# A change to a kernel

A Trainium2 kernel in Tile for eight cores. Each change is traced through the code before it is run; then its result is given, and at the end why.

## The inputs

From the reference program:

~~~python
kernel_name = 'mk_seq_preln_d1_jaxref_r4_c894bc'
~~~

The reference program's inputs, by name, type and shape, before any split over the cores:

~~~text
L0_attn_x: bfloat16 [4, 2048, 256]
L0_attn_wq: bfloat16 [256, 256]
L0_attn_bq: bfloat16 [256]
L0_attn_wk: bfloat16 [256, 256]
L0_attn_bk: bfloat16 [256]
L0_attn_wv: bfloat16 [256, 256]
L0_attn_bv: bfloat16 [256]
L0_attn_wo: bfloat16 [256, 256]
L0_attn_bo: bfloat16 [256]
L0_ffn_Wg: bfloat16 [8, 256, 256]
L0_ffn_Wu: bfloat16 [8, 256, 256]
L0_ffn_Wd: bfloat16 [8, 256, 256]
L0_ffn_Wr: bfloat16 [256, 8]
L0_ffn_temperature: bfloat16 [1]
~~~

## The kernel

This version passes the check below.

~~~python
from concourse import bass, mybir
F32 = mybir.dt.float32
BF16 = mybir.dt.bfloat16
I32 = mybir.dt.int32
ALU = mybir.AluOpType
ACTF = mybir.ActivationFunctionType
ENG = mybir.EngineType
GOLDEN_CENTER = 0.36787944117144233
GOLDEN_LOWER = 0.5 - 0.28768207245178085
GOLDEN_UPPER = 0.5
def input_shard_spec():
    return {"L0_attn_x": (("core_a", "core_b"), None, None)}
MANUAL = {ENG.PE, ENG.DVE, ENG.Activation, ENG.Pool}
class Kern:
    CHUNKS = ((0, 256), (256, 256), (512, 256), (768, 128), (896, 128))
    WARM = 10
    KEEP = 800
    SPILL = 5
    LAG = 2
    def __init__(self, tc, ins, outs):
        self.tc, self.nc = tc, tc.nc
        self.ins, self.out = ins, outs[0]
        self.qa, self.qb, self.due = [], [], []
        self.cols, self.gu = 0, 0
        self.late, self.tiny, self.qd, self.scalers, self.downs = [], [], [], [], 0
    def setup(self):
        nc, tc, ins = self.nc, self.tc, self.ins
        cp = self.const
        x = ins["L0_attn_x"]
        g = nc.gpsimd
        self.pid = nc.partition_id()
        self.par = self.pid % 2
        def load(name, shape, src, eng=None):
            t = cp.tile(shape, BF16, name=name)
            (eng or nc.sync).dma_start(out=t[:], in_=src)
            return t
        w2 = lambda n: ins["L0_attn_" + n][:, :].rearrange("(k p) n -> p k n", p=128)
        row = lambda n: ins["L0_attn_" + n][:].rearrange("(o n) -> o n", o=1)
        xin = lambda c: x[0, 512 * c:512 * (c + 1), :].rearrange("(j p) d -> p j d", p=128)
        xs0 = cp.tile([128, 4, 256], BF16, name="x0")
        for h, e in ((0, nc.sync), (1, nc.scalar)):
            e.dma_start(out=xs0[:, 2 * h:2 * h + 2, :], in_=xin(0)[:, 2 * h:2 * h + 2, :])
        self.x_sb = [xs0]
        self.wraw, self.brow = {}, {}
        self.wraw["wk"] = load("wk", [128, 2, 256], w2("wk"), nc.scalar)
        self.wraw["wq"] = load("wq", [128, 2, 256], w2("wq"), nc.sync)
        self.brow["bk"] = load("bk", [1, 256], row("bk"))
        self.brow["bq"] = load("bq", [1, 256], row("bq"))
        self.wraw["wv"] = load("wv", [128, 2, 256], w2("wv"), nc.sync)
        self.bvb = load("bvb", [128, 256], ins["L0_attn_bv"][:].partition_broadcast(128))
        for c in (1, 2, 3):
            self.x_sb.append(load(f"x{c}", [128, 4, 256], xin(c)))
        self.bob = load("bob", [128, 256], ins["L0_attn_bo"][:].partition_broadcast(128))
        self.tb = load("tb", [128, 1], ins["L0_ffn_temperature"][:].partition_broadcast(128))
        self.xo = cp.tile([128, 8, 256], BF16, name="xo")
        for i in range(8):
            nc.sync.dma_start(out=self.xo[:, i, :], in_=x[0, bass.ds(self.par + 256 * i, 128, step=2), :])
        self.wo = load("wo", [128, 2, 256], w2("wo"))
        self.wr = load("wr", [128, 2, 8], ins["L0_ffn_Wr"][:, :].rearrange("(k p) n -> p k n", p=128))
        self.wg = cp.tile([128, 8, 2, 256], BF16, name="wg")
        self.wu = cp.tile([128, 8, 2, 256], BF16, name="wu")
        self.wd = cp.tile([128, 8, 2, 256], BF16, name="wd")
        for e2 in range(4):
            for t, n in ((self.wg, "Wg"), (self.wu, "Wu"), (self.wd, "Wd")):
                nc.sync.dma_start(out=t[:, 2 * e2:2 * e2 + 2, :, :],
                                  in_=ins["L0_ffn_" + n][2 * e2:2 * e2 + 2, :, :].rearrange("e (k p) n -> p e k n", p=128))
        self.ident = cp.tile([128, 128], BF16, name="ident")
        g.memset(self.ident[:], 1.0)
        g.affine_select(out=self.ident[:], in_=self.ident[:], compare_op=ALU.is_equal, fill=0.0,
                        base=0, pattern=[[-1, 128]], channel_multiplier=1)
        self.mhalf = cp.tile([128, 4], F32, name="mhalf")
        g.memset(self.mhalf[:], -0.5)
        one = cp.tile([1, 1], BF16, name="one")
        nc.vector.memset(one[:], 1.0)
        z = self.zero = cp.tile([128, 512], BF16, name="zero")
        nc.vector.memset(z[:].bitcast(I32), 0)
        w = self.psd.tile([128, 2, 256], F32, name="pd")
        for _ in range(self.WARM):
            self.mm(w[:].rearrange("p a b -> p (a b)"), self.ident[:], z[:], True, True)
        act = cp.tile([1, 1], F32, name="act")
        nc.scalar.activation(out=act[:], in_=one[:], func=ACTF.Exp)
        self.wpad, self.bias = {}, {}
        brow = {}
        for n in ("wk", "wq"):
            w = cp.tile([128, 2, 16, 32], BF16, name=n + "p")
            (nc.vector if n == "wk" else g).memset(w[:].bitcast(I32), 0)
            self.wpad[n] = w
        for n in ("bk", "bq"):
            b = cp.tile([1, 16, 32], BF16, name=n + "p")
            g.memset(b[:].bitcast(I32), 0)
            brow[n] = b
        for n in ("wk", "wq"):
            nc.scalar.copy(self.wpad[n][:, :, :, 0:16], self.wraw[n][:].rearrange("p k (h i) -> p k h i", i=16))
        pt = self.ps.tile([128, 512], F32, name="pbias", tag="gu")
        for m, n in enumerate(("bk", "bq")):
            nc.scalar.copy(brow[n][:, :, 0:16], self.brow[n][:].rearrange("p (h i) -> p h i", i=16))
            bf = brow[n][:].rearrange("p h i -> p (h i)")
            for q in range(4):
                nc.tensor.matmul(pt[:, 4 * m + q:4 * m + q + 1], bf[:, 128 * q:128 * (q + 1)], one[:], start=True, stop=True)
            for k in range(2):
                nc.tensor.matmul(pt[:, 8 + 2 * m + k:9 + 2 * m + k], self.brow[n][:, 128 * k:128 * (k + 1)], one[:], start=True, stop=True)
        bs = cp.tile([128, 12], F32, name="bs")
        nc.scalar.copy(bs[:], pt[:, 0:12])
        self.bias = {"bk": bs[:, 0:4], "bq": bs[:, 4:8], "uk": bs[:, 8:10], "uq": bs[:, 10:12]}
    def init_v(self, c):
        self.nc.gpsimd.memset(self.V[c][:].bitcast(I32)[:, :, :, 8:16], 0x3F803F80)
    def init_kq(self, c):
        for q in range(4):
            self.nc.gpsimd.memset(self.QT[q][c][:].bitcast(I32), 0)
            self.nc.gpsimd.memset(self.KT[q][c][:].bitcast(I32), 0)
    def setup_mask(self):
        nc, cp = self.nc, self.const
        g = nc.gpsimd
        it = cp.tile([128, 64], I32, name="it")
        g.iota(it[:], pattern=[[2, 64]], base=0, channel_multiplier=-1)
        two = cp.tile([128, 2], F32, name="two")
        g.memset(two[:, 0:1], 0.0)
        g.memset(two[:, 1:2], 1.0)
        parf = cp.tile([128, 1], F32, name="parf")
        g.tensor_copy(parf[:], two[:, bass.ds(nc.gpsimd.partition_id() % 2, 1)])
        itf = cp.tile([128, 64], F32, name="itf")
        g.tensor_copy(itf[:], it[:])
        self.mask = cp.tile([128, 1, 1, 64], BF16, name="mask")
        g.tensor_scalar(out=self.mask[:, 0, 0, :], in0=itf[:], scalar1=parf[:, 0:1], scalar2=0.0, op0=ALU.add, op1=ALU.is_ge)
    def bias_xo(self, i):
        self.nc.gpsimd.tensor_add(self.xo[:, i, :], self.xo[:, i, :], self.bob[:])
    def setup3(self):
        nc, cp = self.nc, self.const
        tf = cp.tile([128, 1], F32, name="tf")
        tb = self.tb
        nc.vector.tensor_copy(tf[:], tb[:])
        self.tinv = cp.tile([128, 1], F32, name="tinv")
        nc.vector.reciprocal(self.tinv[:], tf[:])
        nc.vector.tensor_scalar(out=self.tinv[:], in0=self.tinv[:], scalar1=0.5, scalar2=None, op0=ALU.mult)
    def ln_stats(self, src, n, name):
        nc, wp = self.nc, self.small
        st = wp.tile([128, n, 6], F32, name=name + "st")
        mv = wp.tile([128, n, 2], F32, name=name + "mv")
        for j in range(n):
            nc.vector.bn_stats(out=st[:, j, :], in_=src(j))
        for j in range(n):
            nc.vector.bn_aggr(out=mv[:, j, :], in_=st[:, j, :])
        v = wp.tile([128, n], F32, name=name + "v")
        nc.gpsimd.tensor_scalar(out=v[:], in0=mv[:, :, 1], scalar1=1.0, scalar2=1e-5, op0=ALU.mult, op1=ALU.add)
        r = wp.tile([128, n], F32, name=name + "r")
        nc.gpsimd.tensor_tensor(out=r[:], in0=v[:], in1=self.mhalf[:, 0:n], op=ALU.pow)
        return mv, r
    def mm(self, out, lhsT, rhs, start, stop, **kw):
        m = lhsT.shape[-1]
        for r in range(0, m, 32):
            self.nc.tensor.matmul(out[r:r + 32], lhsT[:, r:r + 32], rhs, start=start, stop=stop, **kw)
        self.cols += rhs.free_size()
    def tr(self, out, in_):
        for r in range(0, in_.shape[-1], 32):
            self.nc.tensor.transpose(out[r:r + 32], in_[:, r:r + 32], self.ident[:])
        self.cols += 128
    def ln_apply(self, src, dst, mv, r, n):
        for j in range(n):
            self.nc.vector.tensor_scalar(out=dst[:, j, :], in0=src(j), scalar1=mv[:, j, 0:1], scalar2=r[:, j:j + 1],
                                         op0=ALU.subtract, op1=ALU.mult)
    def proj0(self):
        nc = self.nc
        x = self.x_sb[0]
        xn = self.work.tile([128, 4, 256], BF16, name="xn")
        st = [self.ln_stats(lambda j: x[:, 2 * h + j, :], 2, "l1") for h in range(2)]
        pts = [self.ps.tile([128, 2, 256], BF16, name="ptr", tag="gu") for h in range(2)]
        for h in range(2):
            mv, r = st[h]
            self.ln_apply(lambda j: x[:, 2 * h + j, :], xn[:, 2 * h:2 * h + 2], mv, r, 2)
            for t in range(2):
                for k in range(2):
                    self.tr(pts[h][:, k, 128 * t:128 * (t + 1)], xn[:, 2 * h + t, 128 * k:128 * (k + 1)])
        nc.scalar.copy(self.xnT[0][:, :, 0:256], pts[0][:])
        nc.vector.tensor_copy(self.xnT[0][:, :, 256:512], pts[1][:])
        wk = self.wpad["wk"][:].rearrange("p k h i -> p k (h i)")
        wq = self.wpad["wq"][:].rearrange("p k h i -> p k (h i)")
        def kq_k(g, eng):
            pk = self.ps.tile([128, 512], F32, name="pk", tag="gu")
            for k in range(2):
                self.mm(pk, wk[:, k, 128 * g:128 * (g + 1)], self.xnT[0][:, k, :], k == 0, k == 1)
            if eng is nc.scalar:
                nc.scalar.activation(out=self.KT[g][0][:], in_=pk[:], func=ACTF.Identity, bias=self.bias["bk"][:, g:g + 1], scale=1.0)
            else:
                nc.vector.tensor_scalar(out=self.KT[g][0][:], in0=pk[:], scalar1=self.bias["bk"][:, g:g + 1], scalar2=None, op0=ALU.add)
        def kq_q(g):
            pq = self.ps.tile([128, 256], F32, name="pq", tag="gu")
            for k in range(2):
                nc.tensor.matmul(pq[:], wq[:, k, 128 * g:128 * (g + 1)], self.xnT[0][:, k, bass.ds(self.par, 256, step=2)], start=(k == 0), stop=(k == 1))
            nc.vector.tensor_scalar(out=self.QT[g][0][:], in0=pq[:], scalar1=self.bias["bq"][:, g:g + 1], scalar2=None, op0=ALU.add)
        kq_k(0, nc.scalar)
        kq_q(0)
        V = self.v_pieces(0)
        return [lambda: kq_k(1, nc.vector), lambda: kq_q(1), V[0], V[1],
                lambda: kq_k(2, nc.vector), lambda: kq_q(2), lambda: kq_k(3, nc.vector), lambda: kq_q(3)]
    def v_pieces(self, c):
        nc = self.nc
        def p_v(h):
            def f():
                pv = self.ps.tile([128, 2, 256], F32, name="pv", tag="gu")
                for jj in range(2):
                    j = 2 * h + jj
                    for k in range(2):
                        self.mm(pv[:, jj, :], self.xnT[c][:, k, 128 * j:128 * (j + 1)], self.wraw["wv"][:, k, :], k == 0, k == 1)
                nc.vector.tensor_tensor(out=self.V[c][:, 2 * h:2 * h + 2, :, 0:16], in0=pv[:].rearrange("p j (h i) -> p j h i", i=16),
                                        in1=self.bvb[:].rearrange("p (o h i) -> p o h i", o=1, i=16).to_broadcast([128, 2, 16, 16]), op=ALU.add)
            return f
        return [p_v(0), p_v(1)]
    def ln_pieces(self, c):
        x = self.x_sb[c]
        st = {}
        def p_st():
            st["mv"], st["r"] = self.ln_stats(lambda j: x[:, j, :], 4, "l1")
        def p_ln():
            self.xn[c] = self.work.tile([128, 4, 256], BF16, name="xn")
            self.ln_apply(lambda j: x[:, j, :], self.xn[c], st["mv"], st["r"], 4)
        return p_st, p_ln
    def proj_pieces(self, c):
        nc = self.nc
        def p_tr():
            xn = self.xn[c]
            pt = self.ps.tile([128, 2, 512], BF16, name="ptr", tag="gu")
            for j in range(4):
                for k in range(2):
                    self.tr(pt[:, k, 128 * j:128 * (j + 1)], xn[:, j, 128 * k:128 * (k + 1)])
            nc.vector.tensor_copy(self.xnT[c][:], pt[:])
        def spread(dst, src, h):
            for g in range(2):
                for r in range(4):
                    nc.sync.dma_start(out=dst[2 * h + g][c][32 * r:32 * r + 16, :], in_=src[64 * g + 16 * r:64 * g + 16 * r + 16, :])
        def p_k(h):
            def f():
                pk = self.ps.tile([128, 512], F32, name="pk", tag="gu")
                for k in range(2):
                    self.mm(pk, self.wraw["wk"][:, k, 128 * h:128 * (h + 1)], self.xnT[c][:, k, :], k == 0, k == 1)
                ku = self.work.tile([128, 512], BF16, name="ku")
                nc.vector.tensor_scalar(out=ku[:], in0=pk[:], scalar1=self.bias["uk"][:, h:h + 1], scalar2=None, op0=ALU.add)
                spread(self.KT, ku, h)
            return f
        def p_q(h):
            def f():
                pq = self.ps.tile([128, 256], F32, name="pq", tag="gu")
                for k in range(2):
                    nc.tensor.matmul(pq[:], self.wraw["wq"][:, k, 128 * h:128 * (h + 1)], self.xnT[c][:, k, bass.ds(self.par, 256, step=2)], start=(k == 0), stop=(k == 1))
                qu = self.work.tile([128, 256], BF16, name="qu")
                nc.vector.tensor_scalar(out=qu[:], in0=pq[:], scalar1=self.bias["uq"][:, h:h + 1], scalar2=None, op0=ALU.add)
                spread(self.QT, qu, h)
            return f
        return [p_tr, p_k(0), p_q(0), p_k(1), p_q(1)] + self.v_pieces(c)
    def pairs(self, q0, n):
        d = q0 // 64
        full = lambda js, col: [(j, 0, n, col + n * i) for i, j in enumerate(js)]
        if n == 256:
            res = [([(d + 3, 192, 64, 0), (d, 0, 256, 64)], 320, ((0, 2),)),
                   ([(d + 1, 64, 64, 0), (d + 2, 128, 128, 64), (d + 1, 128, 128, 192)], 320, ((0, 2),))]
            res[0] = (res[0][0][::-1],) + res[0][1:]
            rest = [(j, j + 1) for j in range(0, d, 2)]
        else:
            x = 2 if d % 4 == 2 else 1
            js = list(range(d))
            tail, js = js[d - x:], js[:d - x]
            res = [([(d, 0, 128, 64), (d + 1, 64, 64, 0)] + full(tail, 192), 192 + n * x, ((0, 2),))]
            rest, m = [], -(-len(js) // 4)
            for i in range(m):
                k = -(-len(js) // (m - i))
                rest.append(js[:k])
                js = js[k:]
        return res + [(full(js, 0), n * len(js), ()) for js in rest]
    def later(self, n, f):
        self.due.append([n, f])
    def run_due(self):
        for d in self.due:
            d[0] -= 1
        now = [f for n, f in self.due if n <= 0]
        self.due = [d for d in self.due if d[0] > 0]
        for f in now:
            f()
    def attn(self):
        nc = self.nc
        seq = []
        for c, (q0, nq) in enumerate(self.CHUNKS):
            for g in range(4):
                ps = self.pairs(q0, nq)
                done = 0
                tot = sum(len(p[0]) for p in ps)
                for n, (blks, w, masks) in enumerate(ps):
                    seq.append(dict(c=c, g=g, blks=blks, w=w, masks=masks, first=done, tot=tot, last=(n == len(ps) - 1), start=(n == 0), P={}))
                    done += len(blks)
        N = len(seq)
        left = {c: sum(1 for s in seq if s["c"] == c) for c in range(len(self.CHUNKS))}
        O = None
        self.Osb = {}
        credit = 0.0
        c0 = -1
        self.qk(seq[0], 0)()
        for n in range(N + self.LAG):
            if n < N:
                self.qk(seq[n], 1)()
            self.pop_tiny(2)
            ex = self.qk(seq[n + 1], 0) if n + 1 < N else None
            self.cols = self.gu = 0
            if n < N:
                c = seq[n]["c"]
                rem = left[c]
                if c != c0:
                    c0 = c
                    self.start_chunk(c)
                todo = len(self.qa) + self.downs
                credit = min(2.0, credit + todo / (rem + (self.SPILL if n + rem < N else 0))) if todo else 0.0
                if self.qa:
                    if credit >= 1 and self.qa[0][0]:
                        self.qa.pop(0)[1]()
                        credit -= 1
            if ex:
                ex()
            if n >= self.LAG:
                a = seq[n - self.LAG]
                if a["start"]:
                    O = self.pso.tile([128, 512], F32, name="O")
                self.av(a, O)
                if a["last"]:
                    nq = self.CHUNKS[a["c"]][1]
                    ob = self.osb.tile([128, 256], BF16, name="Osb")
                    nc.vector.tensor_copy(ob[:, 0:nq], O[:, 0:nq])
                    self.Osb[a["g"]] = ob
                    if a["g"] == 3:
                        self.post(a["c"], dict(self.Osb))
            self.pop_tiny(2)
            if n < N:
                self.run_due()
                for _ in range(-(-len(self.qb) // rem)):
                    self.qb.pop(0)()
                    self.pop_tiny(1)
                while credit >= 1:
                    if self.qa and not self.qa[0][0]:
                        self.qa.pop(0)[1]()
                    elif self.qd:
                        self.qd.pop(0)()
                        self.downs -= 1
                    else:
                        break
                    credit -= 1
                self.run_scale()
                left[c] -= 1
                if n >= self.LAG and not a["last"]:
                    while self.cols < self.KEEP * seq[n]["w"] / 512:
                        self.mm(O[:, 256:512], self.ident[:], self.zero[:, 0:256], False, False, skip_group_check=True)
            self.flush_late()
        self.tail, self.fin = True, None
        while not self.fin or self.downs:
            self.run_due()
            if self.qa:
                self.qa.pop(0)[1]()
            if self.qd:
                self.qd.pop(0)()
                self.downs -= 1
            self.run_scale()
            self.flush_late()
            if not self.fin:
                self.pop_tiny(99)
        self.fin()
        while self.due:
            self.run_due()
    def run_scale(self):
        if self.scalers and self.scalers[0]():
            self.scalers.pop(0)
    def pop_tiny(self, k):
        for _ in range(k):
            if self.tiny:
                self.tiny.pop(0)()
    def flush_late(self):
        while self.late:
            self.late.pop(0)()
            self.pop_tiny(1)
    def start_chunk(self, c):
        if c < 3:
            self.qb += self.proj_pieces(c + 1)
        if c < 2:
            a, b = self.ln_pieces(c + 2)
            self.later(3, a)
            self.later(5, b)
    def qk(self, s, u):
        nc = self.nc
        g, w = s["g"], s["w"]
        q0, nq = self.CHUNKS[s["c"]]
        qt, qs = q0 // 256, q0 % 256
        S = self.pss.tile([128, 2, 512], F32, name="S")
        P = self.pp.tile([128, 2, 512], BF16, name="P")
        for (j, qo, k, col) in s["blks"]:
            for b in range(2):
                r = 2 * u + b
                nc.tensor.matmul(S[:, b, col:col + k], self.KT[g][j // 4][32 * r:32 * r + 32, 128 * (j % 4):128 * (j % 4 + 1)],
                                 self.QT[g][qt][32 * r:32 * r + 32, qs + qo:qs + qo + k], start=True, stop=True)
        s["P"][u] = P
        def ex():
            nc.scalar.activation(out=P[:, :, 0:w], in_=S[:, :, 0:w], func=ACTF.Exp, scale=0.25)
            for col, m in s["masks"]:
                v = P[:, :, col:col + 64 * m].rearrange("p b (m t) -> p b m t", t=64)
                nc.gpsimd.tensor_mul(v, v, self.mask[:].to_broadcast([128, 2, m, 64]))
        return ex
    def av(self, s, O):
        nc = self.nc
        g = s["g"]
        nq = self.CHUNKS[s["c"]][1]
        for i, (j, qo, k, col) in enumerate(s["blks"]):
            for r in range(4):
                nc.tensor.matmul(O[32 * r:32 * r + 32, qo:qo + k], self.V[j // 4][:, j % 4, 4 * g + r, :], s["P"][r // 2][:, r % 2, col:col + k],
                                 start=(s["first"] + i == 0), stop=(s["first"] + i == s["tot"] - 1))
    def post(self, c, Osb):
        nc = self.nc
        q0, nq = self.CHUNKS[c]
        T = nq // 128
        st = {}
        def p1():
            for t in range(T):
                self.bias_xo(q0 // 128 + t)
            pt = self.ps.tile([128, 2, 16, 32], BF16, name="pot", tag="gu")
            for t in range(T):
                for g in range(4):
                    self.tr(pt[:, t, 4 * g:4 * g + 4, :].rearrange("p h i -> p (h i)"), Osb[g][:, 128 * t:128 * (t + 1)])
            rc = self.small.tile([128, 2, 16, 1], F32, name="rc")
            nc.vector.reciprocal(rc[:, 0:T], pt[:, 0:T, :, 16:17])
            on = self.work.tile([128, 2, 16, 16], BF16, name="on")
            for t in range(T):
                nc.vector.tensor_tensor(out=on[:, t], in0=pt[:, t, :, 0:16], in1=rc[:, t].to_broadcast([128, 16, 16]), op=ALU.mult)
            st["on"] = on
            self.later(1, p2)
        def p2():
            pt = self.ps.tile([128, 2, 256], BF16, name="pat", tag="gu")
            on = st["on"][:].rearrange("p t h i -> p t (h i)")
            for k in range(2):
                for t in range(T):
                    self.tr(pt[:, k, 128 * t:128 * (t + 1)], on[:, t, 128 * k:128 * (k + 1)])
            at = self.work.tile([128, 2, 256], BF16, name="at")
            nc.vector.tensor_copy(at[:, :, 0:nq], pt[:, :, 0:nq])
            st["at"] = at
            self.later(1, p3)
        def p3():
            px = self.ps.tile([128, 2, 256], F32, name="px", tag="gu")
            at = st["at"]
            for t in range(T):
                for k in range(2):
                    self.mm(px[:, t, :], at[:, k, 128 * t:128 * (t + 1)], self.wo[:, k, :], k == 0, k == 1)
            x1 = self.x1p.tile([128, 2, 256], F32, name="x1")
            i0 = q0 // 128
            nc.vector.tensor_tensor(out=x1[:, 0:T], in0=px[:, 0:T], in1=self.xo[:, i0:i0 + T, :], op=ALU.add)
            st["x1"] = x1
            st["mv"], st["r"] = self.ln_stats(lambda t: x1[:, t, :], T, "l2")
            self.later(1, p3b)
        def p3b():
            x1 = st["x1"]
            xn = self.work.tile([128, 2, 256], BF16, name="xn2")
            self.ln_apply(lambda t: x1[:, t, :], xn, st["mv"], st["r"], T)
            st["xn"] = xn
            self.later(1, p4)
        def p4():
            pt = self.ps.tile([128, 2, 256], BF16, name="pxt", tag="gu")
            for k in range(2):
                for t in range(T):
                    self.tr(pt[:, k, 128 * t:128 * (t + 1)], st["xn"][:, t, 128 * k:128 * (k + 1)])
            xt = self.x1p.tile([128, 2, 256], BF16, name="xt2")
            nc.vector.tensor_copy(xt[:, :, 0:nq], pt[:, :, 0:nq])
            st["xt"] = xt
            self.later(1, p5)
        def p5():
            pl = self.ps.tile([128, 2, 8], F32, name="pl", tag="gu")
            for t in range(T):
                for k in range(2):
                    self.mm(pl[:, t, :], st["xt"][:, k, 128 * t:128 * (t + 1)], self.wr[:, k, :], k == 0, k == 1)
            if c == len(self.CHUNKS) - 1:
                self.route(pl, T, st, None)
                self.fin = lambda: self.last_ffn(c, st)
            else:
                self.route(pl, T, st, lambda: self.later(1, p6))
                self.ffn_pieces(c, st)
        def p6():
            pw = self.ps.tile([16, 128], BF16, name="pw", tag="gu")
            nc.tensor.transpose(pw[0:8 * T], st["W"][:, :, 0:T].rearrange("p e t -> p (e t)"), self.ident[:])
            wt = self.work.tile([16, 128], BF16, name="wt")
            nc.vector.tensor_copy(wt[0:8 * T], pw[0:8 * T])
            dr = self.dram.tile([16, 128], BF16, name=f"wdr{c}")
            nc.sync.dma_start(out=dr[0:8 * T], in_=wt[0:8 * T])
            wb = self.wbp.tile([128, 8, 256], BF16, name="wb")
            nc.sync.dma_start(out=wb[:, :, 0:nq], in_=dr[0:8 * T].rearrange("a q -> (a q)").partition_broadcast(128).rearrange("p (e q) -> p e q", e=8))
            st["wb"] = wb
            self.later(2, lambda: st.update(ready=True))
        self.later(1, p1)
    def route(self, pl, N, st, done):
        nc, sp = self.nc, self.small
        v = nc.vector
        T = lambda n, k=8: sp.tile([128, N, k], F32, name=f"{n}{N}")
        th, z, d, ds, w, fb, m8, rp, fw, u = (T(n) for n in ("th", "zone", "d", "dist", "rw", "fb", "m8", "rep", "fw", "u"))
        ws, no, rs = (T(n, 1) for n in ("ws", "no", "rs"))
        last = done is None
        W = st["W"] = sp.tile([128, 8, N], F32 if last else BF16, name=f"W{N}{last}")
        nc.scalar.activation(out=th[:], in_=pl[:, 0:N, :], func=ACTF.Tanh, scale=self.tinv[:, 0:1])
        q = self.tiny.append
        def exps():
            nc.scalar.activation(out=w[:], in_=ds[:], func=ACTF.Exp, scale=-10.0)
            nc.scalar.activation(out=fb[:], in_=ds[:], func=ACTF.Exp, scale=-1.0 / 0.3)
        def start():
            q(lambda: v.tensor_scalar(out=d[:], in0=th[:], scalar1=0.5, scalar2=0.5 - GOLDEN_CENTER, op0=ALU.mult, op1=ALU.add))
            q(lambda: v.scalar_tensor_tensor(out=ds[:], in0=d[:], scalar=-1.0, in1=d[:], op0=ALU.mult, op1=ALU.max))
            q(lambda: v.tensor_scalar(out=z[:], in0=th[:], scalar1=2 * GOLDEN_LOWER - 1, scalar2=None, op0=ALU.is_ge))
            q(lambda: v.scalar_tensor_tensor(out=z[:], in0=th[:], scalar=2 * GOLDEN_UPPER - 1, in1=z[:], op0=ALU.is_le, op1=ALU.mult))
            if self.tail:
                q(exps)
                rest()
            else:
                q(lambda: self.later(1, lambda: (exps(), self.later(1, rest))))
        def rest():
            q(lambda: v.tensor_mul(w[:], w[:], z[:]))
            for t in range(N):
                q(lambda t=t: v.max(out=m8[:, t, :], in_=fb[:, t, :]))
            q(lambda: v.tensor_reduce(out=ws[:], in_=w[:], axis=mybir.AxisListType.X, op=ALU.add))
            q(lambda: v.memset(m8[:, :, 2:8], 2.0))
            q(lambda: v.tensor_scalar(out=no[:], in0=ws[:], scalar1=1e-8, scalar2=None, op0=ALU.is_lt))
            for t in range(N):
                q(lambda t=t: v.match_replace(out=rp[:, t, :], in_to_replace=m8[:, t, :], in_values=fb[:, t, :], imm_value=0.0))
            q(lambda: v.tensor_sub(fw[:], fb[:], rp[:]))
            for t in range(N):
                q(lambda t=t: v.scalar_tensor_tensor(out=u[:, t, :], in0=fw[:, t, :], scalar=no[:, t, :], in1=w[:, t, :], op0=ALU.mult, op1=ALU.add))
            q(lambda: v.tensor_reduce(out=rs[:], in_=u[:], axis=mybir.AxisListType.X, op=ALU.add))
            q(lambda: v.tensor_scalar(out=rs[:], in0=rs[:], scalar1=1e-8, scalar2=None, op0=ALU.max))
            q(lambda: v.reciprocal(rs[:], rs[:]))
            for t in range(N):
                q(lambda t=t: v.tensor_scalar(out=W[:, :, t], in0=u[:, t, :], scalar1=rs[:, t, :], scalar2=0.5, op0=ALU.mult, op1=ALU.mult))
            if done:
                q(done)
        if self.tail:
            start()
        else:
            self.later(1, start)
    def ffn_pieces(self, c, st):
        nc = self.nc
        q0, nq = self.CHUNKS[c]
        T = nq // 128
        ne = 256 // nq
        U = 8 // ne
        H, A, HW = {}, {}, {}
        D = {}
        def mm(ps, w, u):
            for e in range(ne):
                for i in range(2):
                    for k in range(2):
                        self.mm(ps[:, e, i, :], w[:, ne * u + e, k, 128 * i:128 * (i + 1)], st["xt"][:, k, 0:nq], k == 0, k == 1)
        shape = [128, ne, 2, nq]
        def ps(name):
            if self.tail:
                t = self.pss.tile([128, 2, 512], F32, name="S")
                return t[:, 0, :].rearrange("p (e i q) -> p e i q", e=ne, i=2)
            return self.ps.tile(shape, F32, name=name, tag="gu")[:]
        def gate(u):
            def f():
                pg = ps("pg")
                mm(pg, self.wg, u)
                t = self.work.tile(shape, BF16, name="tanh", tag="tanh")
                nc.scalar.activation(out=t[:], in_=pg, func=ACTF.Tanh, scale=0.5)
                def fin():
                    a = self.work.tile(shape, BF16, name="sil", tag="sil")
                    nc.vector.scalar_tensor_tensor(out=a[:], in0=t[:], scalar=1.0, in1=pg, op0=ALU.add, op1=ALU.mult)
                    A[u] = a
                self.late.append(fin)
            return f
        def up(u):
            def f():
                pu = ps("pu")
                mm(pu, self.wu, u)
                def fin():
                    h = self.hp.tile(shape, BF16, name="h", tag="h")
                    nc.vector.tensor_tensor(out=h[:], in0=pu, in1=A.pop(u)[:], op=ALU.mult)
                    H[u] = h
                self.late.append(fin)
            return f
        def scale(u):
            hw = self.hp.tile(shape, BF16, name="hw", tag="hw")
            w = st["wb"][:, ne * u:ne * (u + 1), 0:nq].rearrange("p e (o q) -> p e o q", o=1).to_broadcast(shape)
            nc.gpsimd.tensor_tensor(out=hw[:], in0=H[u][:], in1=w, op=ALU.mult)
            HW[u] = hw
        def down(u):
            def f():
                if u == 0:
                    D["d"] = self.psd.tile([128, 2, 256], F32, name="pd")
                d = D["d"]
                n = 0
                for e in range(ne):
                    for t in range(T):
                        for i in range(2):
                            self.mm(d[:, t, :], HW[u][:, e, i, 128 * t:128 * (t + 1)], self.wd[:, ne * u + e, i, :],
                                    u == 0 and n == 0, u == U - 1 and e == ne - 1 and i == 1, skip_group_check=True)
                            n += 1
                if u == U - 1:
                    y = self.work.tile([128, 2, 256], BF16, name="y")
                    nc.vector.tensor_tensor(out=y[:, 0:T], in0=d[:, 0:T], in1=st["x1"][:, 0:T], op=ALU.add)
                    self.later(1, lambda: self.send(c, y))
            return f
        def next_scale():
            u = D.setdefault("u", 0)
            if u < U and st.get("ready") and u in H:
                scale(u)
                D["u"] += 1
                self.qd.append(down(u))
            return D["u"] == U
        for u in range(U):
            self.qa.append((True, gate(u)))
            self.qa.append((False, up(u)))
        self.scalers.append(next_scale)
        self.downs += U
    def last_ffn(self, c, st):
        nc = self.nc
        q0, nq = self.CHUNKS[c]
        assert nq == 128
        shape = [128, 2, 2, 128]
        d = [self.pss.tile([128, 2, 512], F32, name="S") for _ in range(2)]
        H = {}
        def gu(u):
            p = []
            for w in (self.wg, self.wu):
                t = [self.ps, self.ps, self.psd, self.pso][2 * (u % 2) + len(p)].tile(shape, F32, name="pg", tag=("gu", "gu", "pd", "O")[2 * (u % 2) + len(p)])
                for e in range(2):
                    for i in range(2):
                        for k in range(2):
                            self.mm(t[:, e, i, :], w[:, 2 * u + e, k, 128 * i:128 * (i + 1)], st["xt"][:, k, 0:128], k == 0, k == 1)
                p.append(t)
            t = self.work.tile(shape, BF16, name="tanh", tag="tanh")
            nc.scalar.activation(out=t[:], in_=p[0][:], func=ACTF.Tanh, scale=0.5)
            self.pop_tiny(3)
            a = self.work.tile(shape, BF16, name="sil", tag="sil")
            nc.vector.scalar_tensor_tensor(out=a[:], in0=t[:], scalar=1.0, in1=p[0][:], op0=ALU.add, op1=ALU.mult)
            self.pop_tiny(3)
            h = H[u] = self.hp.tile(shape, BF16, name="h", tag="h")
            nc.vector.tensor_tensor(out=h[:], in0=p[1][:], in1=a[:], op=ALU.mult)
        def dn(u):
            for e in range(2):
                for i in range(2):
                    self.mm(d[u // 2][:, u % 2, 256 * e:256 * (e + 1)], H[u][:, e, i, :], self.wd[:, 2 * u + e, i, :], i == 0, i == 1)
        self.pop_tiny(5)
        for u in range(6):
            if u < 4:
                gu(u)
            if u >= 2:
                dn(u - 2)
        self.pop_tiny(99)
        acc = st["x1"][:, 0, :]
        y = self.work.tile([128, 2, 256], BF16, name="y")
        wf = st["W"]
        for e in range(8):
            src = d[e // 4][:, (e // 2) % 2, 256 * (e % 2):256 * (e % 2) + 256]
            out = y[:, 0, :] if e == 7 else acc
            nc.vector.scalar_tensor_tensor(out=out, in0=src, scalar=wf[:, e, 0:1], in1=acc, op0=ALU.mult, op1=ALU.add)
        self.send(c, y)
    def send(self, c, y):
        nc, tc = self.nc, self.tc
        q0, nq = self.CHUNKS[c]
        T = nq // 128
        rv = self.rvp.tile([128, 8, 256 * T], BF16, name=f"rv{T}")
        with tc.collective(replica_groups=[list(range(8))], shared_outs=[rv[:]], sems=1) as cc:
            (sem,) = cc.sems
            inc = cc.remote_dma_broadcast_einops(rv[:], y[:, 0:T].rearrange("p t d -> p (t d)"), remote_sem=sem, repeat="R p f -> S p R f")
            cc.wait_inc(sem, inc, acquire=[rv[:]])
        o = self.out[:, 2 * q0:2 * (q0 + nq), :].rearrange("b (t p two) d -> b p t two d", two=2, p=128)
        r = rv[:].rearrange("p (b two) (t d) -> b p t two d", two=2, d=256)
        for b in range(4):
            for t in range(T):
                eng = nc.scalar if self.tail and b % 2 else nc.sync
                eng.dma_start(out=o[b, :, t], in_=r[b, :, t])
    def run(self):
        tc = self.tc
        with (
            tc.sbuf_pool(name="const", bufs=1) as self.const,
            tc.sbuf_pool(name="work", bufs=2) as self.work,
            tc.sbuf_pool(name="small", bufs=2) as self.small,
            tc.sbuf_pool(name="x1p", bufs=3) as self.x1p,
            tc.sbuf_pool(name="wbp", bufs=2) as self.wbp,
            tc.sbuf_pool(name="rvp", bufs=2) as self.rvp,
            tc.sbuf_pool(name="hp", bufs=9) as self.hp,
            tc.sbuf_pool(name="osb", bufs=8) as self.osb,
            tc.sbuf_pool(name="pp", bufs=8) as self.pp,
            tc.tile_pool(name="dram", bufs=1, space=bass.MemoryType.DRAM) as self.dram,
            tc.psum_pool(name="ps", bufs=2) as self.ps,
            tc.psum_pool(name="psd", bufs=1) as self.psd,
            tc.psum_pool(name="pso", bufs=1) as self.pso,
            tc.psum_pool(name="pss", bufs=2) as self.pss,
        ):
            with tc.manual_schedule(engines=MANUAL):
                cp = self.const
                self.xnT = [cp.tile([128, 2, 512], BF16, name=f"xnT{c}") for c in range(4)]
                self.KT = [[cp.tile([128, 512], BF16, name=f"KT{g}_{c}") for c in range(4)] for g in range(4)]
                self.QT = [[cp.tile([128, 256], BF16, name=f"QT{g}_{c}") for c in range(4)] for g in range(4)]
                self.V = [cp.tile([128, 4, 16, 32], BF16, name=f"V{c}") for c in range(4)]
                self.tail = False
                self.setup()
                p0 = self.proj0()
                self.xn = {}
                self.init_v(0)
                self.setup_mask()
                st, ln = self.ln_pieces(1)
                st()
                self.later(2, ln)
                for c in (1, 2, 3):
                    self.init_v(c)
                    self.init_kq(c)
                self.setup3()
                self.qb += p0
                self.attn()
def kernel(tc, ins, outs):
    Kern(tc, ins, outs).run()
~~~

## The check

Each version is built for the chip and then run in the instruction-level simulator with its race detector on. The run must end, and the outputs must be finite and agree with the reference within bounds. A version can fail by a data race, a semaphore race, a deadlock, NaN or inf, wrong values, a read of memory that it has not written, or a refusal by the build. The simulator fills memory that was never written with NaN and refuses most reads of bytes that still belong to an earlier tile. Tile gives a tile its slot at its first write; tiles of one tag take their slots in the order in which the code first writes them, while other ready work may be reordered; a deadlock over slots is found when the kernel is built.

## Change 1, to the kernel above

~~~diff
--- before.py
+++ after.py
@@ -97,17 +97,11 @@
             bf = brow[n][:].rearrange("p h i -> p (h i)")
             for q in range(4):
                 nc.tensor.matmul(pt[:, 4 * m + q:4 * m + q + 1], bf[:, 128 * q:128 * (q + 1)], one[:], start=True, stop=True)
-            for k in range(2):
-                nc.tensor.matmul(pt[:, 8 + 2 * m + k:9 + 2 * m + k], self.brow[n][:, 128 * k:128 * (k + 1)], one[:], start=True, stop=True)
-        bs = cp.tile([128, 12], F32, name="bs")
-        nc.scalar.copy(bs[:], pt[:, 0:12])
-        self.bias = {"bk": bs[:, 0:4], "bq": bs[:, 4:8], "uk": bs[:, 8:10], "uq": bs[:, 10:12]}
+        bs = cp.tile([128, 8], F32, name="bs")
+        nc.scalar.copy(bs[:], pt[:, 0:8])
+        self.bias = {"bk": bs[:, 0:4], "bq": bs[:, 4:8]}
     def init_v(self, c):
         self.nc.gpsimd.memset(self.V[c][:].bitcast(I32)[:, :, :, 8:16], 0x3F803F80)
-    def init_kq(self, c):
-        for q in range(4):
-            self.nc.gpsimd.memset(self.QT[q][c][:].bitcast(I32), 0)
-            self.nc.gpsimd.memset(self.KT[q][c][:].bitcast(I32), 0)
     def setup_mask(self):
         nc, cp = self.nc, self.const
         g = nc.gpsimd
@@ -172,26 +166,30 @@
                     self.tr(pts[h][:, k, 128 * t:128 * (t + 1)], xn[:, 2 * h + t, 128 * k:128 * (k + 1)])
         nc.scalar.copy(self.xnT[0][:, :, 0:256], pts[0][:])
         nc.vector.tensor_copy(self.xnT[0][:, :, 256:512], pts[1][:])
-        wk = self.wpad["wk"][:].rearrange("p k h i -> p k (h i)")
-        wq = self.wpad["wq"][:].rearrange("p k h i -> p k (h i)")
-        def kq_k(g, eng):
+        nc.vector.tensor_copy(self.xnTo[0][:], self.xnT[0][:, :, bass.ds(self.par, 256, step=2)])
+        self.k_piece(0, 0, nc.scalar)()
+        self.q_piece(0, 0)()
+    def k_piece(self, c, g, eng=None):
+        nc = self.nc
+        def f():
+            w = self.wpad["wk"][:].rearrange("p k h i -> p k (h i)")
             pk = self.ps.tile([128, 512], F32, name="pk", tag="gu")
             for k in range(2):
-                self.mm(pk, wk[:, k, 128 * g:128 * (g + 1)], self.xnT[0][:, k, :], k == 0, k == 1)
+                self.mm(pk, w[:, k, 128 * g:128 * (g + 1)], self.xnT[c][:, k, :], k == 0, k == 1)
             if eng is nc.scalar:
-                nc.scalar.activation(out=self.KT[g][0][:], in_=pk[:], func=ACTF.Identity, bias=self.bias["bk"][:, g:g + 1], scale=1.0)
+                nc.scalar.activation(out=self.KT[g][c][:], in_=pk[:], func=ACTF.Identity, bias=self.bias["bk"][:, g:g + 1], scale=1.0)
             else:
-                nc.vector.tensor_scalar(out=self.KT[g][0][:], in0=pk[:], scalar1=self.bias["bk"][:, g:g + 1], scalar2=None, op0=ALU.add)
-        def kq_q(g):
+                nc.vector.tensor_scalar(out=self.KT[g][c][:], in0=pk[:], scalar1=self.bias["bk"][:, g:g + 1], scalar2=None, op0=ALU.add)
+        return f
+    def q_piece(self, c, g):
+        nc = self.nc
+        def f():
+            w = self.wpad["wq"][:].rearrange("p k h i -> p k (h i)")
             pq = self.ps.tile([128, 256], F32, name="pq", tag="gu")
             for k in range(2):
-                nc.tensor.matmul(pq[:], wq[:, k, 128 * g:128 * (g + 1)], self.xnT[0][:, k, bass.ds(self.par, 256, step=2)], start=(k == 0), stop=(k == 1))
-            nc.vector.tensor_scalar(out=self.QT[g][0][:], in0=pq[:], scalar1=self.bias["bq"][:, g:g + 1], scalar2=None, op0=ALU.add)
-        kq_k(0, nc.scalar)
-        kq_q(0)
-        V = self.v_pieces(0)
-        return [lambda: kq_k(1, nc.vector), lambda: kq_q(1), V[0], V[1],
-                lambda: kq_k(2, nc.vector), lambda: kq_q(2), lambda: kq_k(3, nc.vector), lambda: kq_q(3)]
+                self.mm(pq, w[:, k, 128 * g:128 * (g + 1)], self.xnTo[c][:, k, :], k == 0, k == 1)
+            nc.vector.tensor_scalar(out=self.QT[g][c][:], in0=pq[:], scalar1=self.bias["bq"][:, g:g + 1], scalar2=None, op0=ALU.add)
+        return f
     def v_pieces(self, c):
         nc = self.nc
         def p_v(h):
@@ -214,38 +212,17 @@
             self.xn[c] = self.work.tile([128, 4, 256], BF16, name="xn")
             self.ln_apply(lambda j: x[:, j, :], self.xn[c], st["mv"], st["r"], 4)
         return p_st, p_ln
-    def proj_pieces(self, c):
-        nc = self.nc
-        def p_tr():
+    def tr_piece(self, c):
+        nc = self.nc
+        def f():
             xn = self.xn[c]
             pt = self.ps.tile([128, 2, 512], BF16, name="ptr", tag="gu")
             for j in range(4):
                 for k in range(2):
                     self.tr(pt[:, k, 128 * j:128 * (j + 1)], xn[:, j, 128 * k:128 * (k + 1)])
             nc.vector.tensor_copy(self.xnT[c][:], pt[:])
-        def spread(dst, src, h):
-            for g in range(2):
-                for r in range(4):
-                    nc.sync.dma_start(out=dst[2 * h + g][c][32 * r:32 * r + 16, :], in_=src[64 * g + 16 * r:64 * g + 16 * r + 16, :])
-        def p_k(h):
-            def f():
-                pk = self.ps.tile([128, 512], F32, name="pk", tag="gu")
-                for k in range(2):
-                    self.mm(pk, self.wraw["wk"][:, k, 128 * h:128 * (h + 1)], self.xnT[c][:, k, :], k == 0, k == 1)
-                ku = self.work.tile([128, 512], BF16, name="ku")
-                nc.vector.tensor_scalar(out=ku[:], in0=pk[:], scalar1=self.bias["uk"][:, h:h + 1], scalar2=None, op0=ALU.add)
-                spread(self.KT, ku, h)
-            return f
-        def p_q(h):
-            def f():
-                pq = self.ps.tile([128, 256], F32, name="pq", tag="gu")
-                for k in range(2):
-                    nc.tensor.matmul(pq[:], self.wraw["wq"][:, k, 128 * h:128 * (h + 1)], self.xnT[c][:, k, bass.ds(self.par, 256, step=2)], start=(k == 0), stop=(k == 1))
-                qu = self.work.tile([128, 256], BF16, name="qu")
-                nc.vector.tensor_scalar(out=qu[:], in0=pq[:], scalar1=self.bias["uq"][:, h:h + 1], scalar2=None, op0=ALU.add)
-                spread(self.QT, qu, h)
-            return f
-        return [p_tr, p_k(0), p_q(0), p_k(1), p_q(1)] + self.v_pieces(c)
+            nc.vector.tensor_copy(self.xnTo[c][:], self.xnT[c][:, :, bass.ds(self.par, 256, step=2)])
+        return f
     def pairs(self, q0, n):
         d = q0 // 64
         full = lambda js, col: [(j, 0, n, col + n * i) for i, j in enumerate(js)]
@@ -327,7 +304,7 @@
             self.pop_tiny(2)
             if n < N:
                 self.run_due()
-                for _ in range(-(-len(self.qb) // rem)):
+                for _ in range(-(-len(self.qb) // max(1, rem - 1))):
                     self.qb.pop(0)()
                     self.pop_tiny(1)
                 while credit >= 1:
@@ -372,8 +349,12 @@
             self.late.pop(0)()
             self.pop_tiny(1)
     def start_chunk(self, c):
-        if c < 3:
-            self.qb += self.proj_pieces(c + 1)
+        K, Q = self.k_piece, self.q_piece
+        kq = [f(c, g) for g in range(1, 4) for f in (K, Q)] if c < 4 else []
+        nxt = [self.tr_piece(c + 1)] + self.v_pieces(c + 1) + [K(c + 1, 0), Q(c + 1, 0)] if c < 3 else []
+        if c == 0:
+            kq = kq[:2] + self.v_pieces(0) + kq[2:]
+        self.qb += kq + nxt
         if c < 2:
             a, b = self.ln_pieces(c + 2)
             self.later(3, a)
@@ -683,24 +664,23 @@
         ):
             with tc.manual_schedule(engines=MANUAL):
                 cp = self.const
+                self.xnTo = [cp.tile([128, 2, 256], BF16, name=f"xnTo{c}") for c in range(4)]
                 self.xnT = [cp.tile([128, 2, 512], BF16, name=f"xnT{c}") for c in range(4)]
                 self.KT = [[cp.tile([128, 512], BF16, name=f"KT{g}_{c}") for c in range(4)] for g in range(4)]
                 self.QT = [[cp.tile([128, 256], BF16, name=f"QT{g}_{c}") for c in range(4)] for g in range(4)]
                 self.V = [cp.tile([128, 4, 16, 32], BF16, name=f"V{c}") for c in range(4)]
                 self.tail = False
                 self.setup()
-                p0 = self.proj0()
+                self.proj0()
                 self.xn = {}
                 self.init_v(0)
                 self.setup_mask()
+                for c in (1, 2, 3):
+                    self.init_v(c)
                 st, ln = self.ln_pieces(1)
                 st()
                 self.later(2, ln)
-                for c in (1, 2, 3):
-                    self.init_v(c)
-                    self.init_kq(c)
                 self.setup3()
-                self.qb += p0
                 self.attn()
 def kernel(tc, ins, outs):
     Kern(tc, ins, outs).run()
~~~

### Trace

1. The diff, hunk by hunk.
 - Setup: the four unpadded bias matmuls go; `bs` shrinks from 12 to 8 columns; the `uk` and `uq` biases go; `init_kq` (zeroing of `KT` and `QT`) goes.
 - `proj0`: a copy fills `xnTo[0]`; `kq_k` and `kq_q` become the methods `k_piece(c, g)` and `q_piece(c, g)`, with PSUM tag `gu`, bufs 2.
 - `proj_pieces` becomes `tr_piece`; the `spread` DMAs and the tiles `ku` and `qu` go; `xnTo[c]` is filled on the Vector engine.
 - `attn`: the divisor for `qb` becomes `max(1, rem - 1)`.
 - `start_chunk`: a new piece list.
 - `run`: four `xnTo` tiles [128,2,256] BF16; `init_v` moves ahead of the chunk-1 statistics; `self.qb += p0` goes.

2. Bias. `pt` columns 0..7 are written by `4 * m + q` with m in 0..1 and q in 0..3, and `bs` copies `pt[:, 0:8]`. Each column is a single matmul with start and stop, so clearing the bank's written bits harms nothing. No remaining line names `uk` or `uq`. This closes.

3. Who writes the pad rows of `KT` and `QT` without `init_kq`? `self.wpad` is memset to 0 and columns 0..15 of each 32 are filled; `brow` is treated likewise. The piece `k_piece` produces all 128 rows of `pk`, with pad rows 0 plus bias 0, and writes all of `KT[g][c][:]`. `q_piece` does the same for all 256 columns of `QT[g][c]`. The contraction over 32 rows therefore sees zeros in the pads. The removed DMAs carried no manual waits.

4. The new copy: `nc.vector.tensor_copy(self.xnTo[c][:], self.xnT[c][:, :, bass.ds(self.par, 256, step=2)])`. With `par` 0 or 1 the last index is 1 + 2*255 = 511, inside 512. Shapes are [128,2,256] on both sides. The BF16 source starts at a multiple of 2 bytes, which the Trainium skill's SBUF page accepts for VectorE reads. `par` comes from `nc.partition_id()`, not from one engine's call, and already serves PE and the sync queue. The printed lines do not show a Vector use of it, so a small doubt about the register stays. `setup_mask` uses `nc.gpsimd.partition_id()` on Pool, which proves nothing either way.

5. Is the copy ordered after both writers of `xnT[0]`? Columns 0..255 come from `nc.scalar.copy` and 256..511 from the Vector copy. Both are traced before it on the same tile, so Tile derives waits for both, including the same-engine one that the Trainium skill's VectorE page says is needed.

6. `self.mm(pq, w..., self.xnTo[c][:, k, :], ...)`: `out[r:r + 32]` on a tile is the form already used for `pk`. r takes 0, 32, 64, 96, each with its own output quadrant. For k=0 all four start; for k=1 all four accumulate. The PSUM page makes the zero region bank × quadrant, so one quadrant's start does not clear another. `pq` is 256 FP32, half a bank. `rhs.free_size()` is taken on an access pattern. Legal.

7. Is each `KT`/`QT` traced before it is read? At step n the code traces `qk(seq[n], 1)` and `qk(seq[n+1], 0)` before popping `qb`, so group g's pieces must be popped two steps before the group's first entry.
 Chunk 0: `pairs(0, 256)` gives 2 entries per group, n = 0..7. The list is K1 Q1 Va Vb K2 Q2 K3 Q3 tr1 V1a V1b K(1,0) Q(1,0), 13 items.
 - n=0: rem 8, ceil(13/7)=2: K1 Q1. Group 1 starts at n=2 and is first read at n=1.
 - n=1: ceil(11/6)=2: both V pieces. The first `av` is at n=2.
 - n=2: ceil(9/5)=2: K2 Q2; first read at n=3.
 - n=3: ceil(7/4)=2: K3 Q3; first read at n=5.
 - n=4: ceil(5/3)=2: tr1, V1a.
 - n=5: ceil(3/2)=2: V1b, K(1,0).
 - n=6: ceil(1/1)=1: Q(1,0).
 - n=7: `seq[8]` is read with `KT[0][1]` and `QT[0][1]`, both ready. `max(1, 0)` keeps the divisor legal.

8. Chunk 1: 4 entries per group, n = 8..23, 11 items, ceil(11/15)=1 per step. K1 at 8, Q1 at 9; group 1 starts at 12 and is read at 11. K2 Q2 at 10 and 11, read at 15. K3 Q3 at 12 and 13, read at 19. tr2 at 14, V2 at 15 and 16, K(2,0) and Q(2,0) at 17 and 18; read at 23. Chunk 2: 6 entries per group, n = 24..47, one pop per step: K1 Q1 at 24 and 25, read at 29; the last item at 34, read at 47. Chunk 3: n = 48..63, six items; K1 Q1 at 48 and 49, read at 51. Chunk 4 starts at 896, uses `QT[g][3]` and `KT` up to 3, and queues nothing: `c < 4` and `c < 3` are both false, so no index 4 is formed.

9. `xn` readiness. The chunk-1 `ln` has delay 2 and runs at n=1, before tr1 at n=4. `xn[2]` runs at n=4 (delay 5 from n=0), before tr2 at 14. `xn[3]` runs at n=12, before tr3 at n=30. With two `xn` slots, `xn[2]` takes the one of `proj0`, and `xn[3]` that of `xn[1]`, whose last reader was traced at n=4.

10. Could the longer `qb` jam the `gu` slots against FFN pieces? `post(0)` is called at n=9, p1 to p5 run at 9..14, and gates start at n=15. V2a, V2b, K(2,0) and Q(2,0) at 15..18 now overlap them. At n=17: credit is 2, so a gate writes `pg`, held until its `fin` in `late`; K(2,0) then writes `pk`; then `up` writes `pu`, the third tile before `fin`. The slot of `pk` is returned by its Vector add, which is traced before `up`; slots come from a free pool rather than fixed alternation, so `pu` takes that slot while `pg` stays. Each piece returns its slot by its own evacuation. No cycle.

11. The credit arithmetic does not read `qb`. The extra `pop_tiny(1)` calls only bring routing forward; `scale` still waits for `ready` and `H`. `hp` with 9 slots sees no later `h` writes.

12. `init_v` moved: it writes BF16 columns 16..31 of `V[c]`, while `p_v` writes 0..15. Pool merely does its memsets earlier. Space: `xnTo` adds 4 KiB, `ku` and `qu` return 3 KiB; net growth is about 1 KiB.

13. Weighing. No read precedes its write, no slot cycle appears and values keep the same padded layout. The riskiest new accesses are the Vector read at the dynamic offset, closed by the bound 511 and the tracked writers of `xnT`, and the just-in-time `Q(1,0)` at n=6, closed by `max(1, rem - 1)`. The forecast is a pass, with residual doubt about the register on the Vector engine.

Verdict before the run: it passes the check (chance of passing: 87 in 100).

### Result

The version passed the check.

## Why change 1 passed

A near version read memory that it had not written, or went out of bounds:

~~~text
concourse.bass_interp.WorkerFailure: Worker process crashed during simulation: 1 (exit code 1), 2 (exit code 1), 3 (exit code 1), 4 (exit code 1), 5 (exit code 1), 6 (exit code 1), 7 (exit code 1), 8 (exit code 1)
Worker 1 raised ValueError: ku_726: access pattern [[8192, 4], [1, 8192]] at element offset 0, with 2-byte elements, spans bytes [0, 16384) of each partition, counted from the tensor's first byte there, but the tensor's bytes there are [0, 1024). On trn2 a run past the end does not wrap into the next partition: it lands on whatever is allocated after the tensor in the same one. Keep the access inside the tensor, or allocate one tensor that covers the whole range
[cut]
~~~

From that version to this one (the hunks that bear on the fault; 3 others are left out):

~~~diff
--- before.py
+++ after.py
@@ -98,15 +98,9 @@
             for q in range(4):
                 nc.tensor.matmul(pt[:, 4 * m + q:4 * m + q + 1], bf[:, 128 * q:128 * (q + 1)], one[:], start=True, stop=True)
-            for k in range(2):
-                nc.tensor.matmul(pt[:, 8 + 2 * m + k:9 + 2 * m + k], self.brow[n][:, 128 * k:128 * (k + 1)], one[:], start=True, stop=True)
-        bs = cp.tile([128, 12], F32, name="bs")
-        nc.scalar.copy(bs[:], pt[:, 0:12])
-        self.bias = {"bk": bs[:, 0:4], "bq": bs[:, 4:8], "uk": bs[:, 8:10], "uq": bs[:, 10:12]}
+        bs = cp.tile([128, 8], F32, name="bs")
+        nc.scalar.copy(bs[:], pt[:, 0:8])
+        self.bias = {"bk": bs[:, 0:4], "bq": bs[:, 4:8]}
     def init_v(self, c):
         self.nc.gpsimd.memset(self.V[c][:].bitcast(I32)[:, :, :, 8:16], 0x3F803F80)
-    def init_kq(self, c):
-        for q in range(4):
-            self.nc.gpsimd.memset(self.QT[q][c][:].bitcast(I32), 0)
-            self.nc.gpsimd.memset(self.KT[q][c][:].bitcast(I32), 0)
     def setup_mask(self):
         nc, cp = self.nc, self.const
@@ -173,24 +167,28 @@
         nc.scalar.copy(self.xnT[0][:, :, 0:256], pts[0][:])
         nc.vector.tensor_copy(self.xnT[0][:, :, 256:512], pts[1][:])
-        wk = self.wpad["wk"][:].rearrange("p k h i -> p k (h i)")
-        wq = self.wpad["wq"][:].rearrange("p k h i -> p k (h i)")
-        def kq_k(g, eng):
+        nc.vector.tensor_copy(self.xnTo[0][:], self.xnT[0][:, :, bass.ds(self.par, 256, step=2)])
+        self.k_piece(0, 0, nc.scalar)()
+        self.q_piece(0, 0)()
+    def k_piece(self, c, g, eng=None):
+        nc = self.nc
+        def f():
+            w = self.wpad["wk"][:].rearrange("p k h i -> p k (h i)")
             pk = self.ps.tile([128, 512], F32, name="pk", tag="gu")
             for k in range(2):
-                self.mm(pk, wk[:, k, 128 * g:128 * (g + 1)], self.xnT[0][:, k, :], k == 0, k == 1)
+                self.mm(pk, w[:, k, 128 * g:128 * (g + 1)], self.xnT[c][:, k, :], k == 0, k == 1)
             if eng is nc.scalar:
-                nc.scalar.activation(out=self.KT[g][0][:], in_=pk[:], func=ACTF.Identity, bias=self.bias["bk"][:, g:g + 1], scale=1.0)
+                nc.scalar.activation(out=self.KT[g][c][:], in_=pk[:], func=ACTF.Identity, bias=self.bias["bk"][:, g:g + 1], scale=1.0)
             else:
-                nc.vector.tensor_scalar(out=self.KT[g][0][:], in0=pk[:], scalar1=self.bias["bk"][:, g:g + 1], scalar2=None, op0=ALU.add)
-        def kq_q(g):
+                nc.vector.tensor_scalar(out=self.KT[g][c][:], in0=pk[:], scalar1=self.bias["bk"][:, g:g + 1], scalar2=None, op0=ALU.add)
+        return f
+    def q_piece(self, c, g):
+        nc = self.nc
+        def f():
+            w = self.wpad["wq"][:].rearrange("p k h i -> p k (h i)")
             pq = self.ps.tile([128, 256], F32, name="pq", tag="gu")
             for k in range(2):
-                nc.tensor.matmul(pq[:], wq[:, k, 128 * g:128 * (g + 1)], self.xnT[0][:, k, bass.ds(self.par, 256, step=2)], start=(k == 0), stop=(k == 1))
-            nc.vector.tensor_scalar(out=self.QT[g][0][:], in0=pq[:], scalar1=self.bias["bq"][:, g:g + 1], scalar2=None, op0=ALU.add)
-        kq_k(0, nc.scalar)
-        kq_q(0)
-        V = self.v_pieces(0)
-        return [lambda: kq_k(1, nc.vector), lambda: kq_q(1), V[0], V[1],
-                lambda: kq_k(2, nc.vector), lambda: kq_q(2), lambda: kq_k(3, nc.vector), lambda: kq_q(3)]
+                self.mm(pq, w[:, k, 128 * g:128 * (g + 1)], self.xnTo[c][:, k, :], k == 0, k == 1)
+            nc.vector.tensor_scalar(out=self.QT[g][c][:], in0=pq[:], scalar1=self.bias["bq"][:, g:g + 1], scalar2=None, op0=ALU.add)
+        return f
     def v_pieces(self, c):
         nc = self.nc
@@ -224,26 +222,6 @@
                     self.tr(pt[:, k, 128 * j:128 * (j + 1)], xn[:, j, 128 * k:128 * (k + 1)])
             nc.vector.tensor_copy(self.xnT[c][:], pt[:])
-        def spread(dst, src, h):
-            for g in range(2):
-                nc.sync.dma_start(out=dst[2 * h + g][c][:].rearrange("(r i) n -> r i n", i=32)[:, 0:16, :], in_=src[64 * g:64 * g + 64, :].rearrange("(r i) n -> r i n", i=16))
-        def p_k(h):
-            def f():
-                pk = self.ps.tile([128, 512], F32, name="pk", tag="gu")
-                for k in range(2):
-                    self.mm(pk, self.wraw["wk"][:, k, 128 * h:128 * (h + 1)], self.xnT[c][:, k, :], k == 0, k == 1)
-                ku = self.work.tile([128, 512], BF16, name="ku")
-                nc.vector.tensor_scalar(out=ku[:], in0=pk[:], scalar1=self.bias["uk"][:, h:h + 1], scalar2=None, op0=ALU.add)
-                spread(self.KT, ku, h)
-            return f
-        def p_q(h):
-            def f():
-                pq = self.ps.tile([128, 256], F32, name="pq", tag="gu")
-                for k in range(2):
-                    nc.tensor.matmul(pq[:], self.wraw["wq"][:, k, 128 * h:128 * (h + 1)], self.xnT[c][:, k, bass.ds(self.par, 256, step=2)], start=(k == 0), stop=(k == 1))
-                qu = self.work.tile([128, 256], BF16, name="qu")
-                nc.vector.tensor_scalar(out=qu[:], in0=pq[:], scalar1=self.bias["uq"][:, h:h + 1], scalar2=None, op0=ALU.add)
-                spread(self.QT, qu, h)
-            return f
-        return [p_tr, p_k(0), p_q(0), p_k(1), p_q(1)] + self.v_pieces(c)
+            nc.vector.tensor_copy(self.xnTo[c][:], self.xnT[c][:, :, bass.ds(self.par, 256, step=2)])
+        return f
     def pairs(self, q0, n):
         d = q0 // 64
@@ -327,5 +305,5 @@
             if n < N:
                 self.run_due()
-                for _ in range(-(-len(self.qb) // rem)):
+                for _ in range(-(-len(self.qb) // max(1, rem - 1))):
                     self.qb.pop(0)()
                     self.pop_tiny(1)
@@ -372,6 +350,10 @@
             self.pop_tiny(1)
     def start_chunk(self, c):
-        if c < 3:
-            self.qb += self.proj_pieces(c + 1)
+        K, Q = self.k_piece, self.q_piece
+        kq = [f(c, g) for g in range(1, 4) for f in (K, Q)] if c < 4 else []
+        nxt = [self.tr_piece(c + 1)] + self.v_pieces(c + 1) + [K(c + 1, 0), Q(c + 1, 0)] if c < 3 else []
+        if c == 0:
+            kq = kq[:2] + self.v_pieces(0) + kq[2:]
+        self.qb += kq + nxt
         if c < 2:
             a, b = self.ln_pieces(c + 2)
~~~

Two places could have broken. The first is who fills `KT` and `QT` once `init_kq` is gone. In `k_piece`, `self.mm(pk, w[:, k, 128 * g:128 * (g + 1)], ...)` uses the padded weights, so `out=self.KT[g][c][:]` writes all 128 rows, pad rows as zeros; `q_piece` does the same for `QT`. No DMA spreads heads over partitions.

The near version's message shows what this avoids. Its `src[64 * g:64 * g + 64, :].rearrange("(r i) n -> r i n", i=16)` on `ku` [128, 512] gives step 16 × 512 = 8192 and count 4, the `[[8192, 4], [1, 8192]]` printed. Only dim 0 selects partitions, so the 8192-element run spans 16384 bytes where `ku` has 1024. The message states that a run past the end does not wrap into the next partition; the Trainium skill's SBUF and DMA pages give the dim 0 rule. The kernel before the change was protected by eight separate DMAs of 16 rows per `spread`; this version deletes `spread`.

The second is trace order in chunk 0. `max(1, rem - 1)` pops 2, 2, 2, 2, 2, 2, 1, so `Q(1,0)` is traced at n=6. With the old divisor `rem` the pops would be 2, 2, 2, 2, 2, 1, 1, 1, and `qk(seq[8], 0)` at n=7 would precede the write of `QT[0][1]` (not run).

On a chip. No chip run of this version is shown, and a pass in the simulator leaves that open.

The trace in hindsight. The forecast was right. Steps 3 and 7 decided it: full-row writes of `KT` and `QT`, and the 13 pops of chunk 0, which recount as 2, 2, 2, 2, 2, 2, 1 over n=0..6. The chunk 1 to 3 schedules, the credit of 2 at n=17 and the net growth of 1 KiB also recount. Step 4 left open the dynamic offset on the Vector engine; the run settles that it builds and simulates. Step 10 rested on slots coming from a free pool, which the printed lines do not show under `manual_schedule`; the passing build is consistent with it. The trace named no second fault.

To carry over. When DMAs that spread heads over partitions give way to padded projections, check that each new piece writes every row and is traced before its first prefetching read. A rearranged SBUF pattern must reach partitions through dim 0 alone.
